# A change to a kernel

A Trainium2 kernel in raw Bass. Each change is traced through the code before it is run; then its result is given, and at the end why.

## The inputs

The reference program's inputs, by name, type and shape:

~~~text
x: float32 [3125, 32]
src: int32 [53125]
dst: int32 [53125]
edge_type_86: int32 [53125]
edge_weight: float32 [53125]
L0_gnn_weight: float32 [16, 32, 32]
L0_gnn_w_comp: float32 [86, 16]
L0_gnn_self_loop_weight: float32 [32, 32]
L0_gnn_A1_w: float32 [32, 32]
L0_gnn_A1_b: float32 [32]
L0_gnn_A2_w: float32 [32, 32]
L0_gnn_A2_b: float32 [32]
L0_gnn_rel_emb: float32 [86, 32]
~~~

## The kernel

This version passes the check below. Parts that the changes do not touch are left out, as marked.

~~~python
from contextlib import ExitStack
import numpy as np
import concourse.bass as bass
import concourse.mybir as mybir
from concourse.alu_op_type import AluOpType as ALU
F32 = mybir.dt.float32
BF16 = mybir.dt.bfloat16
I32 = mybir.dt.int32
U32 = mybir.dt.uint32
ACT = mybir.ActivationFunctionType
AX = mybir.AxisListType.X
P = 128
D = 32
NB = 16
EPS = 1e-5
SLOTS = 25
HALF = 13
HS = 2 * HALF
GC = 4
KT = NB * D // P
BPT = P // D
KEY = 4096
RECIP, SHIFT = 5243, 17
VW = HALF * D
MW = VW + HALF
LW = D + 1
SRCW = P + D
TABW = 3 * D
def graph_kernel(nc, x, src, dst, etype, weight, bases, w_comp, self_w, a1_w, a1_b, a2_w, a2_b, rel_emb, out):
    N, E, R = x.shape[0], src.shape[0], w_comp.shape[0]
    ROWS = N // SLOTS
    PAD = N
    assert N == ROWS * SLOTS and ROWS < P and MW == HALF * LW
    CH = -(-E // (P * GC)) * GC
    GROUPS = CH // GC
    NBLK = 4
    BR = CH // NBLK
    FULL = E // P
    TAIL = E - FULL * P
    LASTROWS = FULL - (NBLK - 1) * BR
    assert CH == BR * NBLK and LASTROWS == BR - 1 and GROUPS % 2 == 0
    NT = -(-SLOTS // 4)
    SQ = 5
    QS = SLOTS // SQ
    src_tab = nc.dram_tensor("src_tab", [P * SLOTS, SRCW], F32).ap()
    dst_tab = nc.dram_tensor("dst_tab", [P * SLOTS, D], F32).ap()
    self_tab = nc.dram_tensor("self_tab", [P * SLOTS, D], F32).ap()
    x1_tab = nc.dram_tensor("x1_tab", [P * SLOTS, LW], F32).ap()
    chunk_tab = nc.dram_tensor("chunk_tab", [CH, 2 * P], F32).ap()
    type_tab = nc.dram_tensor("type_tab", [CH, P], BF16).ap()
    ctx = ExitStack()
    with ctx:
        def sb(name, shape, dt=F32):
            return ctx.enter_context(nc.sbuf_tensor(name, shape, dt))
        def sem(name):
            return ctx.enter_context(nc.semaphore(name))
        def need(eng, s, n):
            if not (isinstance(n, int) and n <= 0):
                eng.wait_ge(s, n)
        ident_i = sb("ident_i", [P, P], I32)
        ident = sb("ident", [P, P])
# ... lines 62 to 91 left out
        comp_p = sb("comp_p", [R, 3, NB], BF16)
        base_w = sb("base_w", [P, KT, D])
        a_raw = sb("a_raw", [P, 2, D])
        prod_w = sb("prod_w", [P, 4, TABW])
# ... lines 96 to 100 left out
        types_b = [sb(f"types_b{i}", [R, GC * P], BF16) for i in range(2)]
        type_hot = [sb(f"type_hot{i}", [R, GC * P], BF16) for i in range(2)]
        gx = [sb(f"gx{i}", [P, GC, SRCW]) for i in range(2)]
        gy = [sb(f"gy{i}", [P, GC, D]) for i in range(2)]
        compT = [sb(f"compT{i}", [3 * NB, GC * P], BF16) for i in range(2)]
        xsT = [sb(f"xsT{i}", [P, GC * P]) for i in range(2)]
        z_rows = sb("z_rows", [P, SLOTS * 2 * P])
        z = [z_rows[:, i * KT * GC * P:(i + 1) * KT * GC * P].rearrange("p (k e) -> p k e", k=KT) for i in range(2)]
        rows = z_rows[:, :].rearrange("p (s e) -> p s e", s=SLOTS)
        yr = [sb(f"yr{i}", [P, GC, D]) for i in range(2)]
        prod = [sb(f"prod{i}", [P, GC, D]) for i in range(2)]
        score = [sb(f"score{i}", [P, GC]) for i in range(2)]
        score_r = [sb(f"score_r{i}", [P, GC]) for i in range(2)]
        att = [sb(f"att{i}", [P, GC]) for i in range(2)]
        att_lo = [sb(f"att_lo{i}", [P, GC, HALF]) for i in range(2)]
        row_hot = [sb(f"row_hot{i}", [P, GC, 2 * P]) for i in range(2)]
        spread = [sb(f"spread{i}", [P, GC, MW]) for i in range(2)]
        counts = sb("counts", [P, CH * HS])
        src_rows = counts[:, 0:SLOTS * SRCW].rearrange("p (s c) -> p s c", c=SRCW)
        before = sb("before", [P, 2, CH])
        last_f = sb("last_f", [P, SLOTS])
# ... lines 122 to 135 left out
        x1 = sb("x1", [P, SLOTS, LW])
        y_out = sb("y_out", [P, SLOTS, D])
        dst_stage = [sb(f"dst_stage{i}", [P, GC], U32) for i in range(2)]
        g1 = [sb(f"g1{i}", [P, GC, LW]) for i in range(2)]
        slot_hot = [sb(f"slot_hot{i}", [P, GC, HALF]) for i in range(2)]
        acc = ctx.enter_context(nc.psum_tensor("acc", [P, 2, 512], F32))
        rep_ps = ctx.enter_context(nc.psum_tensor("rep_ps", [P, 2, 512], F32))
        comp_ps = ctx.enter_context(nc.psum_tensor("comp_ps", [P, 512], F32))
        xs_ps = ctx.enter_context(nc.psum_tensor("xs_ps", [P, 512], F32))
        msg_ps = ctx.enter_context(nc.psum_tensor("msg_ps", [P, 2, GC, D], F32))
        rel_ps = ctx.enter_context(nc.psum_tensor("rel_ps", [P, 2, GC, D], F32))
        pool_const = sem("pool_const")
        dve_const = sem("dve_const")
        pads_set = sem("pads_set")
        idx_loaded = sem("idx_loaded")
        wgt_loaded = sem("wgt_loaded")
        x_loaded = sem("x_loaded")
        par_loaded = sem("par_loaded")
        small_loaded = sem("small_loaded")
        base_loaded = sem("base_loaded")
# ... lines 156 to 172 left out
        turns = sem("turns")
        gathered = [sem(f"gathered{i}") for i in range(2)]
        comp_ready = sem("comp_ready")
        comp_copied = sem("comp_copied")
        xs_ready = sem("xs_ready")
        xs_copied = sem("xs_copied")
        rel_ready = sem("rel_ready")
        rep_ready = sem("rep_ready")
        z_ready = sem("z_ready")
        msg_ready = sem("msg_ready")
        yr_ready = sem("yr_ready")
        prod_ready = sem("prod_ready")
        score_ready = sem("score_ready")
        relu_ready = sem("relu_ready")
        att_ready = sem("att_ready")
        lo_ready = sem("lo_ready")
        att_lo_ready = sem("att_lo_ready")
        hot_ready = sem("hot_ready")
        spread_ready = sem("spread_ready")
        scattered = sem("scattered")
        counted = sem("counted")
        last_ready = sem("last_ready")
# ... lines 195 to 203 left out
        staged1 = sem("staged1")
        gathered1 = [sem(f"gathered1{i}") for i in range(2)]
        slot_ready1 = sem("slot_ready1")
        hot_ready1 = sem("hot_ready1")
        spread_ready1 = sem("spread_ready1")
        scattered1 = sem("scattered1")
        out_ready = sem("out_ready")
        out_stored = sem("out_stored")
        block = ctx.enter_context(nc.Block())
        def group_loop(first, last, step):
            def run(eng):
                t = first
                end = first + (last - first) // 2 * 2
                with eng.Fori(0, (end - first) // 2) as i:
                    for b in range(2):
                        step(2 * i + (first + b), (first + b) % 2)
                for t in range(end, last):
                    step(t, t % 2)
            return run
        @block.sync
        def _(sp):
            nblk = "(b r) e -> r b e"
            def load_edges(tile, ap, s):
                full = ap[0:(NBLK - 1) * BR * P].rearrange("(b r e) -> r b e", r=BR, e=P)
                sp.dma_start(tile[:, 0:NBLK - 1, :], full).then_inc(s, 16)
                rest = ap[(NBLK - 1) * BR * P:FULL * P].rearrange("(r e) -> r e", e=P)
                sp.dma_start(tile[0:LASTROWS, NBLK - 1, :], rest).then_inc(s, 16)
                sp.dma_start(tile[LASTROWS:BR, NBLK - 1, 0:TAIL],
                             ap[FULL * P:E].rearrange("(r e) -> r e", r=1)).then_inc(s, 16)
            sp.wait_ge(pads_set, 6)
            sp.dma_start(x_sb[0:ROWS, :, :], x.rearrange("(r s) f -> r s f", s=SLOTS)).then_inc(x_loaded, 16)
            load_edges(src_n, src, idx_loaded)
            load_edges(dst_n, dst, idx_loaded)
            load_edges(typ_n, etype, idx_loaded)
            load_edges(wgt_n, weight, wgt_loaded)
            for q in range(4):
                rs = slice(q * D, (q + 1) * D)
                sp.dma_start(a_raw[rs, 0, :], a1_w).then_inc(par_loaded, 16)
                sp.dma_start(a_raw[rs, 1, :], a2_w).then_inc(par_loaded, 16)
                sp.dma_start(prod_w[rs, q, 2 * D:3 * D], self_w).then_inc(par_loaded, 16)
            sp.dma_start(bias_t[:, 0, :], a1_b.rearrange("(r f) -> r f", r=1).to_broadcast([P, D])).then_inc(par_loaded, 16)
            sp.dma_start(bias_t[:, 1, :], a2_b.rearrange("(r f) -> r f", r=1).to_broadcast([P, D])).then_inc(par_loaded, 16)
            sp.dma_start(small_raw[:, 0:D], rel_emb).then_inc(small_loaded, 16)
            sp.dma_start(small_raw[:, D:D + NB], w_comp).then_inc(small_loaded, 16)
            sp.dma_start(base_w[:, :, :], bases.rearrange("b i o -> (b i) o").rearrange("(k m) o -> m k o", k=KT)
                         ).then_inc(base_loaded, 16)
            sp.wait_ge(typ_ready, 1)
            sp.dma_start(type_tab.rearrange(nblk, b=NBLK), typ_nb[:, :, :]).then_inc(types_stored, 16)
            sp.wait_ge(tab_ready, BPT + 3 * NT)
            for tab, tile, s in ((src_tab, src_rows, src_stored), (dst_tab, dst_rows, dst_stored),
                                 (self_tab, self_rows, self_stored)):
                sp.dma_start(tab.rearrange("(r s) f -> r (s f)", s=SLOTS),
                             tile[:, :, :].rearrange("p s f -> p (s f)")).then_inc(s, 16)
            sp.wait_ge(nat_ready, 2)
            sp.dma_start(chunk_tab.rearrange(nblk, b=NBLK), chunk_n[:, :, :]).then_inc(chunk_stored, 16)
            sp.wait_ge(types_stored, 16)
            def load_types(t, b):
                need(sp, type_hot_ready, t - 1)
                sp.dma_start(types_b[b][:, :],
                             type_tab[bass.ds(t * GC, GC), :].rearrange("(a c) e -> a (c e)", a=1).to_broadcast([R, GC * P])
                             ).then_inc(types_loaded[b], 16)
            load_types(0, 0)
            load_types(1, 1)
            group_loop(2, GROUPS, load_types)(sp)
            sp.wait_ge(x1_ready, 1)
            sp.dma_start(x1_tab.rearrange("(r s) f -> r (s f)", s=SLOTS),
                         x1[:, :, :].rearrange("p s f -> p (s f)")).then_inc(x1_stored, 16)
            sp.wait_ge(out_ready, 1)
            sp.dma_start(out.rearrange("(r s) f -> r (s f)", s=SLOTS),
                         y_out[0:ROWS, :, :].rearrange("p s f -> p (s f)")).then_inc(out_stored, 16)
            for s in (types_stored, chunk_stored, src_stored, dst_stored, self_stored, x1_stored, out_stored):
                sp.wait_ge(s, 16)
        @block.gpsimd
        def _(pool):
            g = nc.gpsimd
            small = dict(allow_small_or_imprecise_dtypes=True)
            g.iota(ident_i[:, :], [[1, P]], base=0, channel_multiplier=-1).then_inc(pool_const, 1)
            g.iota(rep_i[:, :, :], [[1, NB], [0, D]], base=0, channel_multiplier=-1).then_inc(pool_const, 1)
            g.iota(iota_k[:, :], [[1, 2 * P]], base=0, channel_multiplier=0, **small).then_inc(pool_const, 1)
            g.iota(iota_lo[:, :], [[1, HALF]], base=0, channel_multiplier=0, **small).then_inc(pool_const, 1)
            g.iota(type_id[:, :], [[0, 1]], base=0, channel_multiplier=1, **small).then_inc(pool_const, 1)
            g.iota(node_id[:, :], [[1, SLOTS]], base=0, channel_multiplier=SLOTS, **small).then_inc(pool_const, 1)
            g.iota(pos_key[:, :], [[KEY, P]], base=0, channel_multiplier=0, **small).then_inc(pool_const, 1)
            pool.wait_ge(src_stored, 16)
            pool.wait_ge(dst_stored, 16)
            pool.wait_ge(idx_ready, 1)
            def gather_group(t, b, done):
                need(pool, gathered[b], done)
                g.tensor_copy(stage[b][:, :, :], idx_all[:, :, bass.ds(t * GC, GC)]).then_inc(staged, 1)
                need(pool, score_ready, t - 1)
                need(pool, xs_ready, t - 1)
                pool.wait_ge(staged, t + 1)
                pool.sem_inc(turns, 1)
                for j in range(GC):
                    g.indirect_dma_start(gx[b][:, j, :], None, src_tab,
                                         bass.IndirectOffsetOnAxis(stage[b][:, 0, j:j + 1], 0)).then_inc(gathered[b], 16)
                    g.indirect_dma_start(gy[b][:, j, :], None, dst_tab,
                                         bass.IndirectOffsetOnAxis(stage[b][:, 1, j:j + 1], 0)).then_inc(gathered[b], 16)
            gather_group(0, 0, 0)
            gather_group(1, 1, 0)
            with pool.Fori(1, GROUPS // 2) as i:
                for b in range(2):
                    gather_group(2 * i + b, b, i * (32 * GC))
            pool.wait_ge(chunk_stored, 16)
            pool.wait_ge(self_stored, 16)
            pool.wait_ge(last_ready, 1)
            for s in range(SLOTS):
                g.indirect_dma_start(rows[:, s, :], None, chunk_tab,
                                     bass.IndirectOffsetOnAxis(last_chunk[:, s:s + 1], 0)).then_inc(rows_in[s // SQ], 16)
            for s in range(SLOTS):
                if s % SQ == 0:
                    pool.wait_ge(last_src_ready, s // SQ + 1)
                g.indirect_dma_start(curr[:, s, :], None, self_tab,
                                     bass.IndirectOffsetOnAxis(last_src[:, s:s + 1], 0)).then_inc(curr_in, 16)
            pool.wait_ge(x1_stored, 16)
            def gather_group1(t, b, done):
                need(pool, gathered1[b], done)
                g.tensor_copy(dst_stage[b][:, :], idx_all[:, 1, bass.ds(t * GC, GC)]).then_inc(staged1, 1)
                need(pool, spread_ready1, (t - 1) * GC)
                pool.wait_ge(staged1, t + 1)
                pool.sem_inc(turns, 1)
                for j in range(GC):
                    g.indirect_dma_start(g1[b][:, j, :], None, x1_tab,
                                         bass.IndirectOffsetOnAxis(dst_stage[b][:, j:j + 1], 0)).then_inc(gathered1[b], 16)
            gather_group1(0, 0, 0)
            gather_group1(1, 1, 0)
            with pool.Fori(1, GROUPS // 2) as i:
                for b in range(2):
                    gather_group1(2 * i + b, b, i * (16 * GC))
        @block.tensor
        def _(pe):
            te = nc.tensor
            pe.wait_ge(dve_const, 1)
            pe.wait_ge(nat_ready, 2)
            pe.wait_ge(wgt_loaded, 48)
            for ps, tile in ((acc[:, 0, :], src_nf[:, :, :]), (acc[:, 1, :], chunk_n[:, :, 0:P]),
                             (comp_ps[:, :], wgt_n[:, :, :])):
                for b in range(NBLK):
                    m = te.transpose(ps[:, b * BR:(b + 1) * BR], tile[:, b, :], ident[0:BR, 0:BR])
                m.then_inc(prep_pe, 1)
            pe.wait_ge(x_loaded, 16)
            pe.wait_ge(weights_ready, 1)
            for j in range(NT):
                ns = min(4, SLOTS - 4 * j)
                if j >= 2:
                    pe.wait_ge(xT_copied, j - 1)
                te.transpose(xs_ps[0:ns * D, (j % 2) * P:(j % 2) * P + P],
                             x_sb[:, 4 * j:4 * j + ns, :].rearrange("p s f -> p (s f)"), ident[:, :]
                             ).then_inc(prep_pe, 1)
                pe.wait_ge(xT_copied, j + 1)
                if j >= 2:
                    pe.wait_ge(tab_ready, BPT + 3 * (j - 1))
                te.matmul(rep_ps[:, j % 2, 0:ns * TABW], xT[0:ns * D, j, :],
                          prod_w[0:ns * D, 0:ns, :].rearrange("p s c -> p (s c)"),
                          start=True, stop=True).then_inc(prep_pe, 1)
            pe.wait_ge(idx_ready, 1)
            for h in range(2):
                m = te.matmul(acc[:, h, 0:MW], zeros[:, :], zrow[:, 0:MW], start=True, stop=True)
            m.then_inc(acc_cleared, 1)
            pe.wait_ge(tab_ready, BPT + 3 * NT)
            pe.wait_ge(parts_ready, 1)
            pe.wait_ge(base_loaded, 16)
            def lookups(t, b, got):
                pe.wait_ge(type_hot_ready, t + 1)
                need(pe, comp_copied, t)
                te.matmul(comp_ps[0:3 * NB, :], comp_p[:, :, :].rearrange("r a c -> r (a c)"), type_hot[b][:, :],
                          start=True, stop=True).then_inc(comp_ready, 1)
                need(pe, xs_copied, t)
                pe.wait_ge(gathered[b], got)
                for j in range(GC):
                    m = te.transpose(xs_ps[:, j * P:(j + 1) * P], gx[b][:, j, 0:P], ident[:, :])
                m.then_inc(xs_ready, 1)
                need(pe, yr_ready, t - 1)
                for j in range(GC):
                    for a in range(3):
                        m = te.matmul(rel_ps[:, b, j, :], type_hot[b][:, j * P:(j + 1) * P], rel_p[:, a, :],
                                      start=(a == 0), stop=(a == 2))
                m.then_inc(rel_ready, 1)
            def repeat_comp(t, b, k):
                if k == 0:
                    pe.wait_ge(comp_copied, t + 1)
                need(pe, z_ready, t * KT + k - 1)
                te.matmul(rep_ps[:, k % 2, :], rep[:, k * P:(k + 1) * P], compT[b][:, :],
                          start=True, stop=True).then_inc(rep_ready, 1)
            def scatter(t, b, j):
                if j == 0:
                    pe.wait_ge(hot_ready, t + 1)
                pe.wait_ge(spread_ready, t * GC + j + 1)
                need(pe, counted, t * GC + j)
                for h in range(2):
                    m = te.matmul(acc[:, h, 0:MW], row_hot[b][:, j, h * P:(h + 1) * P], spread[b][:, j, :],
                                  start=False, stop=True, skip_group_check=True)
                m.then_inc(scattered, 1)
            def messages(t, b):
                pe.wait_ge(z_ready, (t + 1) * KT)
                for j in range(GC):
                    for k in range(KT):
                        m = te.matmul(msg_ps[:, b, j, :], z[b][:, k, j * P:(j + 1) * P], base_w[:, k, :],
                                      start=(k == 0), stop=(k == KT - 1))
                m.then_inc(msg_ready, 1)
            lookups(0, 0, 32 * GC)
            for k in range(KT):
                repeat_comp(0, 0, k)
            messages(0, 0)
            lookups(1, 1, 32 * GC)
            def slot(t, b, got):
                repeat_comp(t, b, 0)
                repeat_comp(t, b, 1)
                scatter(t - 1, 1 - b, 0)
                repeat_comp(t, b, 2)
                scatter(t - 1, 1 - b, 1)
                repeat_comp(t, b, 3)
                scatter(t - 1, 1 - b, 2)
                scatter(t - 1, 1 - b, 3)
                messages(t, b)
                if got is not None:
                    lookups(t + 1, 1 - b, got)
            with pe.Fori(0, GROUPS // 2 - 1) as i:
                slot(2 * i + 1, 1, (i + 2) * (32 * GC))
                slot(2 * i + 2, 0, (i + 2) * (32 * GC))
            slot(GROUPS - 1, 1, None)
            for j in range(GC):
                scatter(GROUPS - 1, 1, j)
            pe.wait_ge(acc_read, 1)
            pe.wait_ge(counted, CH)
            for h in range(2):
                m = te.matmul(acc[:, h, 0:MW], zeros[:, :], zrow[:, 0:MW], start=True, stop=True)
            m.then_inc(acc_cleared, 1)
            def scatter1(t, b):
                pe.wait_ge(hot_ready1, t + 1)
                for j in range(GC):
                    pe.wait_ge(spread_ready1, t * GC + (j + 1))
                    for h in range(2):
                        m = te.matmul(acc[:, h, 0:MW], row_hot[b][:, j, h * P:(h + 1) * P], spread[b][:, j, :],
                                      start=False, stop=True, skip_group_check=True)
                    m.then_inc(scattered1, 1)
            with pe.Fori(0, GROUPS // 2) as i:
                for b in range(2):
                    scatter1(2 * i + b, b)
        @block.scalar
        def _(act):
            sc = nc.scalar
            def copy_lookups(t, b):
                act.wait_ge(comp_ready, t + 1)
                need(act, rep_ready, (t - 1) * KT)
                sc.activation(compT[b][:, :], comp_ps[0:3 * NB, :], ACT.Copy).then_inc(comp_copied, 1)
                act.wait_ge(xs_ready, t + 1)
                need(act, z_ready, (t - 1) * KT)
                sc.activation(xsT[b][:, :], xs_ps[:, :], ACT.Copy).then_inc(xs_copied, 1)
            def count(t, j):
                c = t * GC + j
                act.wait_ge(scattered, c + 1)
                sc.activation(counts[:, bass.ds(c * HS, HS)].rearrange("p (h l) -> p h l", h=2),
                              acc[:, :, VW:MW], ACT.Copy).then_inc(counted, 1)
            def attention(t, b):
                act.wait_ge(score_ready, t + 1)
                sc.activation(score_r[b][:, :], score[b][:, :], ACT.Relu, scale=float(D) ** -0.5).then_inc(relu_ready, 1)
                act.wait_ge(relu_ready, t + 1)
                sc.activation(att[b][:, :], score_r[b][:, :], ACT.Tanh).then_inc(att_ready, 1)
            copy_lookups(0, 0)
            attention(0, 0)
            copy_lookups(1, 1)
            def slot(t, b, more):
                count(t - 1, 0)
                attention(t, b)
                count(t - 1, 1)
                count(t - 1, 2)
                count(t - 1, 3)
                if more:
                    copy_lookups(t + 1, 1 - b)
            with act.Fori(0, GROUPS // 2 - 1) as i:
                slot(2 * i + 1, 1, True)
                slot(2 * i + 2, 0, True)
            slot(GROUPS - 1, 1, False)
            for j in range(GC):
                count(GROUPS - 1, j)
            for n in range(2):
                act.wait_ge(var_ready, n + 1)
                sc.activation(std[:, :], var[:, :], ACT.Sqrt, bias=eps_t[:, 0:1], scale=1.0 / D).then_inc(std_ready, 1)
        @block.vector
        def _(ve):
            v = nc.vector
            done = [0]
            def link(ins):
                done[0] += 1
                ins.then_inc(dve, 1)
                ve.wait_ge(dve, done[0])
            def slots_b(ap, n=D):
                return ap.unsqueeze(2).to_broadcast([P, ap.shape[1], n])
            v.memset(src_n[:, NBLK - 1, :], PAD).then_inc(pads_set, 1)
            v.memset(dst_n[:, NBLK - 1, :], PAD).then_inc(pads_set, 1)
# ... lines 495 to 502 left out
            ve.wait_ge(pool_const, 7)
            v.tensor_scalar(ident[:, :], ident_i[:, :], 0.0, None, ALU.is_equal).then_inc(dve_const, 1)
            link(v.tensor_scalar(rep_i[:, :, :], rep_i[:, :, :], NB - 1, None, ALU.bitwise_and))
            link(v.tensor_scalar(rep[:, :], rep_i[:, :, :].rearrange("p b f -> p (b f)"), 0.0, None, ALU.is_equal))
# ... lines 507 to 510 left out
            v.tensor_tensor(chunk_n[:, :, P:2 * P], src_nf[:, :, :],
                            pos_key[0:BR, :].unsqueeze(1).to_broadcast([BR, NBLK, P]), ALU.add).then_inc(nat_ready, 1)
            ve.wait_ge(par_loaded, 14 * 16)
            for q in range(4):
# ... lines 515 to 521 left out
            for j in range(NT):
# ... lines 523 to 528 left out
                bias = [bias_t[:, a, :].unsqueeze(1).to_broadcast([P, ns, D]) for a in range(2)]
                v.tensor_tensor(src_rows[:, s, P:SRCW], got[:, :, 0:D], bias[0], ALU.add).then_inc(tab_ready, 1)
                v.tensor_tensor(dst_rows[:, s, :], got[:, :, D:2 * D], bias[1], ALU.add).then_inc(tab_ready, 1)
                v.tensor_copy(self_rows[:, s, :], got[:, :, 2 * D:3 * D]).then_inc(tab_ready, 1)
            ve.wait_ge(prep_pe, 3)
            for a in range(2):
# ... lines 535 to 542 left out
            link(v.scalar_tensor_tensor(k_all[:, :, :], half_f[:, :, :], float(P), row_f[:, :, :], ALU.mult, ALU.add))
            link(v.scalar_tensor_tensor(lo_all[:, :, :], half_f[:, :, :], -float(HALF), slot_f[:, :, :],
                                        ALU.mult, ALU.add))
            v.memset(has_in[:, :], 0.0).then_inc(idx_ready, 1)
            ve.wait_ge(small_loaded, 32)
# ... lines 548 to 554 left out
            v.memset(last_f[:, :], 0.0).then_inc(parts_ready, 1)
            def type_one_hot(t, b, got):
                ve.wait_ge(types_loaded[b], got)
                need(ve, rel_ready, t - 1)
                v.tensor_scalar(type_hot[b][:, :], types_b[b][:, :], type_id[0:R, 0:1], None,
                                ALU.is_equal).then_inc(type_hot_ready, 1)
            def times_x(t, b, k):
                ve.wait_ge(rep_ready, t * KT + (k + 1))
                if k == 0:
                    ve.wait_ge(xs_copied, t + 1)
                    need(ve, msg_ready, t - 1)
                v.tensor_tensor(z[b][:, k, :], rep_ps[:, k % 2, :], xsT[b][:, :], ALU.mult).then_inc(z_ready, 1)
            def one_hots(t, b, a, hot, lo, hot_sem, lo_sem):
                c = bass.ds(t * GC, GC)
                v.tensor_tensor(lo, iota_lo[:, :].unsqueeze(1).to_broadcast([P, GC, HALF]),
                                lo_all[:, a, c].unsqueeze(2).to_broadcast([P, GC, HALF]),
                                ALU.is_equal).then_inc(lo_sem, 1)
                v.tensor_tensor(hot, iota_k[:, :].unsqueeze(1).to_broadcast([P, GC, 2 * P]),
                                k_all[:, a, c].unsqueeze(2).to_broadcast([P, GC, 2 * P]),
                                ALU.is_equal).then_inc(hot_sem, 1)
            def spread_msg(t, b, j):
                if j == 0:
                    ve.wait_ge(msg_ready, t + 1)
                    ve.wait_ge(att_lo_ready, t + 1)
                v.tensor_tensor(spread[b][:, j, 0:VW].rearrange("p (l f) -> p l f", f=D),
                                att_lo[b][:, j, :].unsqueeze(2).to_broadcast([P, HALF, D]),
                                msg_ps[:, b, j, :].unsqueeze(1).to_broadcast([P, HALF, D]),
                                ALU.mult).then_inc(spread_ready, 1)
            def slot(t, b, got, first=False):
                if not first:
                    spread_msg(t - 1, 1 - b, 0)
                times_x(t, b, 0)
                ve.wait_ge(rel_ready, t + 1)
                v.tensor_tensor(yr[b][:, :, :], rel_ps[:, b, :, :], gy[b][:, :, :], ALU.add).then_inc(yr_ready, 1)
                if not first:
                    spread_msg(t - 1, 1 - b, 1)
                ve.wait_ge(yr_ready, t + 1)
                v.tensor_tensor(prod[b][:, :, :], yr[b][:, :, :], gx[b][:, :, P:SRCW], ALU.mult).then_inc(prod_ready, 1)
                times_x(t, b, 1)
                ve.wait_ge(prod_ready, t + 1)
                need(ve, att_ready, t - 1)
                v.tensor_reduce(score[b][:, :], prod[b][:, :, :], AX, ALU.add).then_inc(score_ready, 1)
                if not first:
                    spread_msg(t - 1, 1 - b, 2)
                times_x(t, b, 2)
                need(ve, scattered, (t - 1) * GC)
                one_hots(t, b, 1, row_hot[b][:, :, :], spread[b][:, :, VW:MW], hot_ready, lo_ready)
                if not first:
                    spread_msg(t - 1, 1 - b, 3)
                times_x(t, b, 3)
                if got is not None:
                    type_one_hot(t + 1, 1 - b, got)
                ve.wait_ge(att_ready, t + 1)
                ve.wait_ge(lo_ready, t + 1)
                v.tensor_tensor(att_lo[b][:, :, :], spread[b][:, :, VW:MW],
                                att[b][:, :].unsqueeze(2).to_broadcast([P, GC, HALF]), ALU.mult).then_inc(att_lo_ready, 1)
            type_one_hot(0, 0, 16)
            ve.wait_ge(gathered[0], 32 * GC)
            slot(0, 0, 16, first=True)
            with ve.Fori(0, GROUPS // 2 - 1) as i:
                ve.wait_ge(gathered[1], (i + 1) * (32 * GC))
                slot(2 * i + 1, 1, i * 16 + 32)
                ve.wait_ge(gathered[0], (i + 2) * (32 * GC))
                slot(2 * i + 2, 0, i * 16 + 32)
            ve.wait_ge(gathered[1], (GROUPS // 2) * (32 * GC))
            slot(GROUPS - 1, 1, None)
            for j in range(GC):
                spread_msg(GROUPS - 1, 1, j)
            ve.wait_ge(counted, CH)
            cnt = counts[:, :].rearrange("p (c s) -> p s c", s=HS)
            for s in range(SLOTS):
                link(v.tensor_scalar(before[:, s % 2, :], cnt[:, s, :], counts[:, (CH - 1) * HS + s:(CH - 1) * HS + s + 1],
                                     0.0, ALU.is_lt, ALU.add, accum_out=last_f[:, s:s + 1]))
            v.tensor_copy(last_chunk[:, :], last_f[:, :]).then_inc(last_ready, 1)
            ve.wait_ge(scattered, CH)
            v.tensor_scalar(has_in[:, :], counts[:, (CH - 1) * HS:(CH - 1) * HS + SLOTS], 0.0, None, ALU.is_gt)
            v.tensor_copy(h0[:, 0:HALF, :], acc[:, 0, 0:VW].rearrange("p (l f) -> p l f", f=D))
            link(v.tensor_copy(h0[:, HALF:SLOTS, :],
                               acc[:, 1, 0:(SLOTS - HALF) * D].rearrange("p (l f) -> p l f", f=D)))
            v.memset(score[0][:, :], 0.0).then_inc(acc_read, 1)
            for q in range(QS):
                ss = slice(q * SQ, (q + 1) * SQ)
                ve.wait_ge(rows_in[q], 16 * SQ)
                for s in range(q * SQ, (q + 1) * SQ):
                    m = v.scalar_tensor_tensor(keyed[:, s, :], rows[:, s, 0:P], node_id[:, s:s + 1], rows[:, s, P:2 * P],
                                               ALU.is_equal, ALU.mult)
                link(m)
                link(v.tensor_reduce(key_f[:, ss], keyed[:, ss, :], AX, ALU.max))
                link(v.tensor_copy(key_u[:, ss], key_f[:, ss]))
                v.tensor_scalar(last_src[:, ss], key_u[:, ss], KEY - 1, None, ALU.bitwise_and).then_inc(last_src_ready, 1)
            def layer_norm(h, o, n):
                link(v.tensor_reduce(mean[:, :], h[:, :, :], AX, ALU.add))
                link(v.tensor_scalar(mean[:, :], mean[:, :], 1.0 / D, None, ALU.mult))
                link(v.tensor_tensor(cen[:, :, :], h[:, :, :], slots_b(mean[:, :]), ALU.subtract))
                link(v.tensor_tensor(sq[:, :, :], cen[:, :, :], cen[:, :, :], ALU.mult))
                v.tensor_reduce(var[:, :], sq[:, :, :], AX, ALU.add).then_inc(var_ready, 1)
                ve.wait_ge(std_ready, n)
                link(v.reciprocal(rstd[:, :], std[:, :]))
                link(v.tensor_tensor(o, cen[:, :, :], slots_b(rstd[:, :]), ALU.mult))
# ... lines 654 to 657 left out
            layer_norm(h1, x1[:, :, 0:D], 1)
            v.memset(score[0][:, :], 0.0).then_inc(x1_ready, 1)
            def spread1(t, b, got, reuse):
                if reuse:
                    ve.wait_ge(scattered1, (t - 1) * GC)
# ... lines 663 to 665 left out
                v.tensor_tensor(att_lo[b][:, :, :], slot_hot[b][:, :, :],
                                w_all[:, c].unsqueeze(2).to_broadcast([P, GC, HALF]), ALU.mult).then_inc(att_lo_ready, 1)
                ve.wait_ge(att_lo_ready, t + (GROUPS + 1))
                ve.wait_ge(gathered1[b], got)
                for j in range(GC):
                    v.tensor_tensor(spread[b][:, j, :].rearrange("p (l f) -> p l f", f=LW),
                                    att_lo[b][:, j, :].unsqueeze(2).to_broadcast([P, HALF, LW]),
                                    g1[b][:, j, :].unsqueeze(1).to_broadcast([P, HALF, LW]),
                                    ALU.mult).then_inc(spread_ready1, 1)
            spread1(0, 0, 16 * GC, False)
            spread1(1, 1, 16 * GC, False)
# ... lines 677 to 686 left out
            layer_norm(h0, y_out[:, :, :], 2)
            v.memset(score[0][:, :], 0.0).then_inc(out_ready, 1)
_INS = ["x", "src", "dst", "edge_type_86", "edge_weight", "L0_gnn_weight", "L0_gnn_w_comp", "L0_gnn_self_loop_weight",
        "L0_gnn_A1_w", "L0_gnn_A1_b", "L0_gnn_A2_w", "L0_gnn_A2_b", "L0_gnn_rel_emb"]
def kernel(**inputs):
# ... lines 692 to 697 left out
    for name in _INS:
        a = _np.ascontiguousarray(inputs[name])
        arrays[f"in_{name}_dram"] = a
        args.append(nc.dram_tensor(f"in_{name}_dram", a.shape, _mybir.dt.from_np(a.dtype), kind="ExternalInput").ap())
    shape = tuple(inputs["x"].shape)
    out = nc.dram_tensor("out_0_dram", shape, _mybir.dt.float32, kind="ExternalOutput").ap()
# ... lines 704 to 707 left out
~~~

## The check

Each version is built for the chip and then run in the instruction-level simulator with its race detector on. The run must end, and the outputs must be finite and agree with the reference within bounds. A version can fail by a data race, a semaphore race, a deadlock, NaN or inf, wrong values, a read of memory that it has not written, or a refusal by the build. The simulator fills memory that was never written with NaN and refuses most reads of bytes that still belong to an earlier tile. The race detector takes semaphore waits and drains, with what follows from them, as order. Queue order serves between TensorE's matmuls and transposes, except in the row-tile case below; on another engine it does not order a compute instruction's write after an earlier compute instruction's read, whatever the distance. It also counts as data races, when nothing orders them, two engines on one PSUM bank and 32-partition quadrant, reads included; two matmuls from different row tiles of one tiling mode into one bank and quadrant; and two Pool instructions in which different Q7 cores both read or both write the same 16 partitions, the cores being counted from each operand's start partition. A wait on an engine's compute instruction covers its earlier compute instructions. Most reads of SBUF or PSUM bytes last written under another tensor's name are refused, padding included.

## Change 1, to the kernel above

~~~diff
--- before.py
+++ after.py
@@ -107,6 +107,7 @@
         z_rows = sb("z_rows", [P, SLOTS * 2 * P])
         z = [z_rows[:, i * KT * GC * P:(i + 1) * KT * GC * P].rearrange("p (k e) -> p k e", k=KT) for i in range(2)]
         rows = z_rows[:, :].rearrange("p (s e) -> p s e", s=SLOTS)
+        msgT = [sb(f"msgT{i}", [P, P]) for i in range(2)]
         yr = [sb(f"yr{i}", [P, GC, D]) for i in range(2)]
         prod = [sb(f"prod{i}", [P, GC, D]) for i in range(2)]
         score = [sb(f"score{i}", [P, GC]) for i in range(2)]
@@ -142,7 +143,9 @@
         rep_ps = ctx.enter_context(nc.psum_tensor("rep_ps", [P, 2, 512], F32))
         comp_ps = ctx.enter_context(nc.psum_tensor("comp_ps", [P, 512], F32))
         xs_ps = ctx.enter_context(nc.psum_tensor("xs_ps", [P, 512], F32))
-        msg_ps = ctx.enter_context(nc.psum_tensor("msg_ps", [P, 2, GC, D], F32))
+        msg_bank = ctx.enter_context(nc.psum_tensor("msg_bank", [P, 3, GC, D], F32))
+        msgT_ps = msg_bank[:, 0, :, :].rearrange("p c f -> p (c f)")
+        msg_ps = msg_bank[:, 1:3, :, :]
         rel_ps = ctx.enter_context(nc.psum_tensor("rel_ps", [P, 2, GC, D], F32))
         pool_const = sem("pool_const")
         dve_const = sem("dve_const")
@@ -179,6 +182,8 @@
         rel_ready = sem("rel_ready")
         rep_ready = sem("rep_ready")
         z_ready = sem("z_ready")
+        msgT_ready = sem("msgT_ready")
+        msgT_copied = sem("msgT_copied")
         msg_ready = sem("msg_ready")
         yr_ready = sem("yr_ready")
         prod_ready = sem("prod_ready")
@@ -210,16 +215,20 @@
         out_ready = sem("out_ready")
         out_stored = sem("out_stored")
         block = ctx.enter_context(nc.Block())
-        def group_loop(first, last, step):
-            def run(eng):
-                t = first
-                end = first + (last - first) // 2 * 2
-                with eng.Fori(0, (end - first) // 2) as i:
-                    for b in range(2):
-                        step(2 * i + (first + b), (first + b) % 2)
-                for t in range(end, last):
-                    step(t, t % 2)
-            return run
+        def pairs(eng, first, last, step):
+            with eng.Fori(first // 2, last // 2) as i:
+                for b in range(2):
+                    step(2 * i + b, b)
+        def slots(eng, slot):
+            slot(0, 0, 0, mid=False, old=False)
+            slot(1, 1, 0, old=False)
+            with eng.Fori(1, GROUPS // 2 - 1) as i:
+                for b in range(2):
+                    slot(2 * i + b, b, i)
+            slot(GROUPS - 2, 0, GROUPS // 2 - 1)
+            slot(GROUPS - 1, 1, GROUPS // 2 - 1, ahead=False)
+            slot(GROUPS, 0, GROUPS // 2, new=False, ahead=False)
+            slot(GROUPS + 1, 1, GROUPS // 2, new=False, mid=False, ahead=False)
         @block.sync
         def _(sp):
             nblk = "(b r) e -> r b e"
@@ -264,7 +273,7 @@
                              ).then_inc(types_loaded[b], 16)
             load_types(0, 0)
             load_types(1, 1)
-            group_loop(2, GROUPS, load_types)(sp)
+            pairs(sp, 2, GROUPS, load_types)
             sp.wait_ge(x1_ready, 1)
             sp.dma_start(x1_tab.rearrange("(r s) f -> r (s f)", s=SLOTS),
                          x1[:, :, :].rearrange("p s f -> p (s f)")).then_inc(x1_stored, 16)
@@ -394,36 +403,33 @@
                     m = te.matmul(acc[:, h, 0:MW], row_hot[b][:, j, h * P:(h + 1) * P], spread[b][:, j, :],
                                   start=False, stop=True, skip_group_check=True)
                 m.then_inc(scattered, 1)
-            def messages(t, b):
-                pe.wait_ge(z_ready, (t + 1) * KT)
+            def messages(t, b, k):
+                if k == 0:
+                    pe.wait_ge(z_ready, (t + 1) * KT)
+                    need(pe, msgT_copied, t)
                 for j in range(GC):
-                    for k in range(KT):
-                        m = te.matmul(msg_ps[:, b, j, :], z[b][:, k, j * P:(j + 1) * P], base_w[:, k, :],
-                                      start=(k == 0), stop=(k == KT - 1))
-                m.then_inc(msg_ready, 1)
+                    m = te.matmul(msgT_ps[j * D:(j + 1) * D, :], base_w[:, k, :], z[b][:, k, j * P:(j + 1) * P],
+                                  start=(k == 0), stop=(k == KT - 1))
+                if k == KT - 1:
+                    m.then_inc(msgT_ready, 1)
+            def turn_messages(t, b):
+                pe.wait_ge(msgT_copied, t + 1)
+                te.transpose(msg_ps[:, b, :, :].rearrange("p c f -> p (c f)"), msgT[b][:, :], ident[:, :]
+                             ).then_inc(msg_ready, 1)
+            def slot(t, b, half, new=True, mid=True, old=True, ahead=True):
+                for j in range(GC):
+                    if new:
+                        repeat_comp(t, b, j)
+                    if mid:
+                        messages(t - 1, 1 - b, j)
+                    if old:
+                        scatter(t - 2, b, j)
+                if ahead:
+                    lookups(t + 1, 1 - b, (half + 1 if b == 0 else half + 2) * (32 * GC))
+                if mid:
+                    turn_messages(t - 1, 1 - b)
             lookups(0, 0, 32 * GC)
-            for k in range(KT):
-                repeat_comp(0, 0, k)
-            messages(0, 0)
-            lookups(1, 1, 32 * GC)
-            def slot(t, b, got):
-                repeat_comp(t, b, 0)
-                repeat_comp(t, b, 1)
-                scatter(t - 1, 1 - b, 0)
-                repeat_comp(t, b, 2)
-                scatter(t - 1, 1 - b, 1)
-                repeat_comp(t, b, 3)
-                scatter(t - 1, 1 - b, 2)
-                scatter(t - 1, 1 - b, 3)
-                messages(t, b)
-                if got is not None:
-                    lookups(t + 1, 1 - b, got)
-            with pe.Fori(0, GROUPS // 2 - 1) as i:
-                slot(2 * i + 1, 1, (i + 2) * (32 * GC))
-                slot(2 * i + 2, 0, (i + 2) * (32 * GC))
-            slot(GROUPS - 1, 1, None)
-            for j in range(GC):
-                scatter(GROUPS - 1, 1, j)
+            slots(pe, slot)
             pe.wait_ge(acc_read, 1)
             pe.wait_ge(counted, CH)
             for h in range(2):
@@ -459,24 +465,26 @@
                 act.wait_ge(score_ready, t + 1)
                 sc.activation(score_r[b][:, :], score[b][:, :], ACT.Relu, scale=float(D) ** -0.5).then_inc(relu_ready, 1)
                 act.wait_ge(relu_ready, t + 1)
+                need(act, att_lo_ready, t - 1)
                 sc.activation(att[b][:, :], score_r[b][:, :], ACT.Tanh).then_inc(att_ready, 1)
+            def slot(t, b, half, new=True, mid=True, old=True, ahead=True):
+                if old:
+                    count(t - 2, 0)
+                if new:
+                    attention(t, b)
+                if old:
+                    count(t - 2, 1)
+                    count(t - 2, 2)
+                if mid:
+                    act.wait_ge(msgT_ready, t)
+                    need(act, msg_ready, t - 2)
+                    sc.activation(msgT[1 - b][:, :], msgT_ps[:, :], ACT.Copy).then_inc(msgT_copied, 1)
+                if old:
+                    count(t - 2, 3)
+                if ahead:
+                    copy_lookups(t + 1, 1 - b)
             copy_lookups(0, 0)
-            attention(0, 0)
-            copy_lookups(1, 1)
-            def slot(t, b, more):
-                count(t - 1, 0)
-                attention(t, b)
-                count(t - 1, 1)
-                count(t - 1, 2)
-                count(t - 1, 3)
-                if more:
-                    copy_lookups(t + 1, 1 - b)
-            with act.Fori(0, GROUPS // 2 - 1) as i:
-                slot(2 * i + 1, 1, True)
-                slot(2 * i + 2, 0, True)
-            slot(GROUPS - 1, 1, False)
-            for j in range(GC):
-                count(GROUPS - 1, j)
+            slots(act, slot)
             for n in range(2):
                 act.wait_ge(var_ready, n + 1)
                 sc.activation(std[:, :], var[:, :], ACT.Sqrt, bias=eps_t[:, 0:1], scale=1.0 / D).then_inc(std_ready, 1)
@@ -562,7 +570,7 @@
                 ve.wait_ge(rep_ready, t * KT + (k + 1))
                 if k == 0:
                     ve.wait_ge(xs_copied, t + 1)
-                    need(ve, msg_ready, t - 1)
+                    need(ve, msgT_ready, t - 1)
                 v.tensor_tensor(z[b][:, k, :], rep_ps[:, k % 2, :], xsT[b][:, :], ALU.mult).then_inc(z_ready, 1)
             def one_hots(t, b, a, hot, lo, hot_sem, lo_sem):
                 c = bass.ds(t * GC, GC)
@@ -580,46 +588,45 @@
                                 att_lo[b][:, j, :].unsqueeze(2).to_broadcast([P, HALF, D]),
                                 msg_ps[:, b, j, :].unsqueeze(1).to_broadcast([P, HALF, D]),
                                 ALU.mult).then_inc(spread_ready, 1)
-            def slot(t, b, got, first=False):
-                if not first:
-                    spread_msg(t - 1, 1 - b, 0)
-                times_x(t, b, 0)
-                ve.wait_ge(rel_ready, t + 1)
-                v.tensor_tensor(yr[b][:, :, :], rel_ps[:, b, :, :], gy[b][:, :, :], ALU.add).then_inc(yr_ready, 1)
-                if not first:
-                    spread_msg(t - 1, 1 - b, 1)
-                ve.wait_ge(yr_ready, t + 1)
-                v.tensor_tensor(prod[b][:, :, :], yr[b][:, :, :], gx[b][:, :, P:SRCW], ALU.mult).then_inc(prod_ready, 1)
-                times_x(t, b, 1)
-                ve.wait_ge(prod_ready, t + 1)
-                need(ve, att_ready, t - 1)
-                v.tensor_reduce(score[b][:, :], prod[b][:, :, :], AX, ALU.add).then_inc(score_ready, 1)
-                if not first:
-                    spread_msg(t - 1, 1 - b, 2)
-                times_x(t, b, 2)
-                need(ve, scattered, (t - 1) * GC)
-                one_hots(t, b, 1, row_hot[b][:, :, :], spread[b][:, :, VW:MW], hot_ready, lo_ready)
-                if not first:
-                    spread_msg(t - 1, 1 - b, 3)
-                times_x(t, b, 3)
-                if got is not None:
-                    type_one_hot(t + 1, 1 - b, got)
-                ve.wait_ge(att_ready, t + 1)
-                ve.wait_ge(lo_ready, t + 1)
-                v.tensor_tensor(att_lo[b][:, :, :], spread[b][:, :, VW:MW],
-                                att[b][:, :].unsqueeze(2).to_broadcast([P, GC, HALF]), ALU.mult).then_inc(att_lo_ready, 1)
+            def slot(t, b, half, new=True, mid=True, old=True, ahead=True):
+                if old:
+                    spread_msg(t - 2, b, 0)
+                if new:
+                    times_x(t, b, 0)
+                    ve.wait_ge(rel_ready, t + 1)
+                    ve.wait_ge(gathered[b], (half + 1) * (32 * GC))
+                    v.tensor_tensor(yr[b][:, :, :], rel_ps[:, b, :, :], gy[b][:, :, :], ALU.add).then_inc(yr_ready, 1)
+                if old:
+                    spread_msg(t - 2, b, 1)
+                if new:
+                    times_x(t, b, 1)
+                    ve.wait_ge(yr_ready, t + 1)
+                    v.tensor_tensor(prod[b][:, :, :], yr[b][:, :, :], gx[b][:, :, P:SRCW], ALU.mult
+                                    ).then_inc(prod_ready, 1)
+                if old:
+                    spread_msg(t - 2, b, 2)
+                if new:
+                    times_x(t, b, 2)
+                    ve.wait_ge(prod_ready, t + 1)
+                    need(ve, relu_ready, t - 1)
+                    v.tensor_reduce(score[b][:, :], prod[b][:, :, :], AX, ALU.add).then_inc(score_ready, 1)
+                if old:
+                    spread_msg(t - 2, b, 3)
+                if new:
+                    times_x(t, b, 3)
+                if ahead:
+                    type_one_hot(t + 1, 1 - b, (half + 1 if b == 1 else half) * 16 + 16)
+                if mid:
+                    u, c = t - 1, 1 - b
+                    need(ve, scattered, (u - 1) * GC)
+                    one_hots(u, c, 1, row_hot[c][:, :, :], spread[c][:, :, VW:MW], hot_ready, lo_ready)
+                    ve.wait_ge(att_ready, u + 1)
+                    ve.wait_ge(lo_ready, u + 1)
+                    v.tensor_tensor(att_lo[c][:, :, :], spread[c][:, :, VW:MW],
+                                    att[c][:, :].unsqueeze(2).to_broadcast([P, GC, HALF]), ALU.mult
+                                    ).then_inc(att_lo_ready, 1)
             type_one_hot(0, 0, 16)
-            ve.wait_ge(gathered[0], 32 * GC)
-            slot(0, 0, 16, first=True)
-            with ve.Fori(0, GROUPS // 2 - 1) as i:
-                ve.wait_ge(gathered[1], (i + 1) * (32 * GC))
-                slot(2 * i + 1, 1, i * 16 + 32)
-                ve.wait_ge(gathered[0], (i + 2) * (32 * GC))
-                slot(2 * i + 2, 0, i * 16 + 32)
-            ve.wait_ge(gathered[1], (GROUPS // 2) * (32 * GC))
-            slot(GROUPS - 1, 1, None)
-            for j in range(GC):
-                spread_msg(GROUPS - 1, 1, j)
+            slots(ve, slot)
             ve.wait_ge(counted, CH)
             cnt = counts[:, :].rearrange("p (c s) -> p s c", s=HS)
             for s in range(SLOTS):
~~~

### Trace

1. The diff in order.
   - SBUF: two new tiles `msgT0/1`, [128,128] F32, 512 B per partition each.
   - PSUM: `msg_ps` becomes `msg_bank` [P,3,GC,D]. `msgT_ps` is its index 0 and `msg_ps` its indices 1 and 2.
   - Semaphores `msgT_ready` and `msgT_copied` are added.
   - `group_loop` gives way to `pairs` and `slots`, and `load_types` uses `pairs`.
   - TensorE: `messages` takes one k per call and writes `msgT_ps`; `turn_messages` is new; `slot` becomes three-deep (new t, mid t-1, old t-2).
   - ScalarE: `attention` gains a wait on `att_lo_ready`; `slot` gains a copy `msgT_ps` -> `msgT`.
   - VectorE: `times_x` waits on `msgT_ready` instead of `msg_ready`; `slot` is reordered, with the `scattered` wait moved, `relu_ready` in place of `att_ready`, and `gathered` waited inside.

2. Space. `msg_bank` takes 3*4*32*4 = 1536 B per partition. Banks: `acc` 2, `rep_ps` 2, `comp_ps`, `xs_ps`, `rel_ps` and `msg_bank` 1 each, so 8 of 8. The three parts of `msg_bank` lie in one 2 KiB bank: bytes 0-511 for `msgT_ps`, 512-1535 for `msg_ps`. SBUF grows by 1 KiB; the total cannot be formed from the printed lines.

3. Is the new matmul legal? `te.matmul(msgT_ps[j * D:(j + 1) * D, :], base_w[:, k, :], z[b][:, k, ...])` has K=128, M=32 and N=128, with output starting at partitions 0, 32, 64 and 96. These are different column tiles with full rows, so no two row tiles meet. `start=(k == 0)` clears the whole bank on one quadrant only, as the Trainium skill's PSUM page states, so each j has its own bits. No matmul into another part of this bank comes between k=0 and k=3 of a group: `turn_messages` follows all four, and the scatters write `acc`. The cleared bits leave the `msg_ps` data in place. The sums survive.

4. The transpose: `msgT[b]` is [32j+f, edge], so its transpose is [edge, 32j+f], matching `msg_ps[:, b, j, f]`. It waits `msgT_copied >= t + 1`, so `msgT[b]` is written under its own name before the read. F32 goes to F32. Shapes and values close.

5. Loop counts. `pairs(sp, 2, GROUPS, ...)` runs i from 1 to GROUPS//2-1, so t = 2..GROUPS-1. `slots` covers 0, 1, then 2..GROUPS-3, GROUPS-2, GROUPS-1 and two drain slots. `lookups` got: slot 0 waits 128 on buffer 1; slot 1 waits 2*128 on buffer 0 for group 2; slot 2 (half 1) waits 256 on buffer 1 for group 3. Type waits: slot 0 gives 16, slot 1 gives 32, slot 2 gives 32. The counts agree.

6. Could it deadlock? In slot t, PE's `scatter(t-2, b, 1)` needs `counted` (t-2)*4+1, given by ACT's `count(t-2, 0)` before `attention(t)`. `attention(t)` needs `score_ready` t+1, hence `times_x(t, 2)`, hence `repeat_comp(t, b, 2)`, which PE issues before `scatter(t-2, b, 2)`, the first scatter needing the count after `attention`. ACT's copy waits `msgT_ready` t, which needs `messages(t-1, 3)` after `scatter(t-2, 2)`; that needs `counted` +2, issued earlier on ACT. `turn_messages` then waits on that copy. `attention` waits `att_lo_ready` t-1, incremented at the end of VectorE's slot t-1. No cycle appears.

7. Buffer reuse after the removed waits. `times_x(t)` overwrites `z[b]`, last read by `messages(t-2)`, and `msgT_ready` t-1 covers that. `att[b]` is rewritten after `att_lo_ready` t-1, so the reader for t-2 is done. `score[b]` is read only by Relu, and `relu_ready` t-1 covers group t-2. `one_hots(u)` waits `scattered` (u-1)*4, covering group u-2 on the same buffers. ACT rewrites `msgT[1-b]` in slot t for group t-1 after `msg_ready` t-2, covering the transpose of group t-3. These close.

8. Are PE writes to `msg_bank` ordered with VectorE reads of it? The reader is `spread_msg(t - 2, b, j)`, taking `msg_ps[:, b, j, :]` on all 128 partitions. The PE writer is `messages(t - 1, 1 - b, j)`, covering all four quadrants of the same bank. Take t = 2.
   - PE at the end of slot 1: `turn_messages(0, 0)` raises `msg_ready` to 1. In slot 2, `repeat_comp(2, 0, 0)` needs `z_ready` 7, then `messages(1, 1, 0)` needs `z_ready` 8 and `msgT_copied` 1, and writes `msgT_ps`.
   - VectorE: `times_x(1, 1, 3)` raises `z_ready` to 8 in slot 1. Then come `type_one_hot(2)`, `one_hots(0)` and `att_lo` for group 0, and only then, in slot 2, `spread_msg(0, 0, 0)`, after `msg_ready` 1 and `att_lo_ready` 1.
   
   So `z_ready` 8 is met before the spread is issued and says nothing about it. The first PE wait that covers the spread's read is in `scatter(0, 0, 0)` (`spread_ready` 1), which stands after `messages(1, 1, 0)`. Conversely `msg_ready` 1 covers only PE work through `turn_messages(0, 0)`. Nothing orders the two accesses in either direction.

9. Do disjoint columns excuse it? The Trainium skill's PSUM page says any two engines on one bank and 32-partition quadrant collide, disjoint columns included, and that guarding must be by bank and quadrant, not address. VectorE reads bytes 512-639 while PE writes bytes 0-511 of the same bank in every quadrant. The finding stands: a bank conflict.

10. The old loop for contrast: `scatter(t - 1, 1 - b, 3)` stood before `messages(t, b)`, and its `spread_ready` wait ended all reads of the bank before PE wrote it. The new interleaving removes that cover. The same hole recurs at t = 2 with `messages(1, 1, 1)` against `spread_msg(0, 0, 1)`: the scatter between covers only j = 0. It recurs in each later slot that has both `mid` and `old`, the last being slot GROUPS.

11. A second place: ACT's copy reads `msgT_ps` after `msgT_ready` t, which implies `spread_ready` only through j = 2 of group t-2, by way of `scatter(t-2, b, 2)`. `spread_msg(t - 2, b, 3)` may still be reading the bank. Two engines' reads on one bank and quadrant also count, so this is another conflict.

12. Weighing. Shapes, sums, counts and progress close. The unordered PE write and VectorE read in one bank come first, in slot 2; the ACT and VectorE read pair follows. The missing order is in the code on any schedule, so the race detector is expected to report it before any value is compared. The forecast is a data race of the PSUM bank kind.

Verdict before the run: it fails with a data race (chance of passing: 4 in 100).

### Result

The version failed with a data race.

~~~text
PsumBankConflict: PSUM bank conflict (core 0): DVE READ(msg_bank) and the earlier PE WRITE(msg_bank) both use PSUM bank 6, partitions 0-31, and nothing orders them: the earlier instruction is PE instruction #106 and engine DVE is only synchronized with PE instructions through #104.
Prior Instruction I-720 :  PE Matmult wait:S[msgT_copied]>=R[PE_tmp_717] out=[dt.float32@msg_bank_set:[[384, 32], [1, 128]]] in=[dt.float32@z_rows_set+2048:[[6400, 128], [1, 128]], dt.float32@base_w_set:[[128, 128], [1, 32]]] start_tensor_calc=True stop_tensor_calc=False tile_size=(128, 32) tile_position=(0, 0) 
Current Instruction I-1525 : DVE TensorTensor wait:S[att_lo_ready]>=R[DVE_tmp_1521] out=[dt.float32@spread0_set:[[1716, 128], [1, 416]]] in=[dt.float32@att_lo0_set:[[52, 128], [1, 13], [0, 32]], dt.float32@msg_bank_set+128:[[384, 128], [0, 13], [1, 32]]] op=AluOpType.mult  update:S[spread_ready]++1
~~~

## Trying a fix

Step 8 found it: I-720, reading `z_rows_set+2048`, is `messages(1, 1, 0)` at j=0; I-1525 is `spread_msg(0, 0, 0)`, and DVE's #104 stops short of #106. Moving `msgT_ps` into `comp_ps`, a bank only PE and ACT use here, also cures step 11; sharing needs one PE wait.

~~~diff
--- before.py
+++ after.py
@@ -144,7 +144,6 @@
         comp_ps = ctx.enter_context(nc.psum_tensor("comp_ps", [P, 512], F32))
         xs_ps = ctx.enter_context(nc.psum_tensor("xs_ps", [P, 512], F32))
-        msg_bank = ctx.enter_context(nc.psum_tensor("msg_bank", [P, 3, GC, D], F32))
-        msgT_ps = msg_bank[:, 0, :, :].rearrange("p c f -> p (c f)")
-        msg_ps = msg_bank[:, 1:3, :, :]
+        msgT_ps = comp_ps[:, 0:P]
+        msg_ps = ctx.enter_context(nc.psum_tensor("msg_ps", [P, 2, GC, D], F32))
         rel_ps = ctx.enter_context(nc.psum_tensor("rel_ps", [P, 2, GC, D], F32))
         pool_const = sem("pool_const")
@@ -376,4 +375,5 @@
                 pe.wait_ge(type_hot_ready, t + 1)
                 need(pe, comp_copied, t)
+                need(pe, msgT_copied, t - 1)
                 te.matmul(comp_ps[0:3 * NB, :], comp_p[:, :, :].rearrange("r a c -> r (a c)"), type_hot[b][:, :],
                           start=True, stop=True).then_inc(comp_ready, 1)
~~~

`repeat_comp(t, b, 0)` waits for `comp_copied` before `messages` writes the shared bank, and `lookups` now waits for `msgT_copied` before overwriting it. ACT copies `msgT_ps` before `copy_lookups`, so no cycle forms. `scatter(t - 2, b, 3)` ends the reads of `msg_ps` before the next transpose. PSUM stays at 8 banks. The remaining risk is a hidden fault in the reordered slots; the recounted buffer reuses close, so passing is likely. Chance of passing: 88 in 100.

The patched version passed the check.

The run confirms that the patched version has no race or deadlock that the check sees, with values within bounds; it was not run on a chip. The patch cures the fault: `msgT_ps` leaves the bank of `msg_ps`. The two hunks were not tested apart. Given up is an overlap: the `comp_ps` matmul in `lookups(t + 1)` now waits for ACT's copy of group t-1. That only PE and ACT use `comp_ps` holds for the printed group loop. In the setup PE also transposes `wgt_n` into it, and the reader of that result stands in left-out lines, so the try rests on them there.

## Why change 1 failed

The rule is both the checker's and the Trainium skill's PSUM page's: two engines may not touch one PSUM bank and 32-partition quadrant unordered, disjoint columns included. Before the change, `scatter(t - 1, 1 - b, 3)`, with its `spread_ready` wait, stood before `messages(t, b)`.

A run on the chip can go wrong too: the page reports PSUM_COLLISION and wrong read data when such accesses overlap (not run here).

The trace in hindsight. The forecast was right. Step 8 decided it, and it holds. A recount of PE's instructions confirms its t = 2: 28 in the setup, 17 in each `lookups`, 4 in slot 0 and 20 in slot 1 before `lookups(2)` give 103, so `turn_messages(0, 0)` is the 104th and, after one `repeat_comp`, the first matmul of `messages(1, 1, 0)` the 106th. Step 9 holds as well: element 128 is its byte 512. The recounts agree: 1536 B, `z_ready` 7 and 8, lookups 128, 256, 256, type waits 16, 32, 32.

Step 11's ACT copy against `spread_msg(t - 2, b, 3)` also stands in the failing code (not reported, since the check stopped earlier); the patched version lacks it, as `msgT_ps` is in the bank of `comp_ps`. The result does not test step 6's freedom from deadlock in the failing version; the patched version, with the same slots and one more PE wait, ran to the end. No deciding step rested on left-out lines.

To carry over. When a pipeline is re-staggered and a new PSUM intermediate is packed into a bank another engine uses, check for each slot that every two accesses by different engines to one bank and quadrant are ordered, since the wait that used to do so may now come later than the write.
